# A change to a kernel

A Trainium2 kernel in raw Bass. Each change is traced through the code before it is run; then its result is given, and at the end why.

## The inputs

From the reference program:

~~~python
kernel_name = 'mk_flamingo_gated_d2_seqx_r4_aa1a4b'
~~~

The reference program's inputs, by name, type and shape:

~~~text
x: float32 [8, 112, 256]
ctx_1024: float32 [8, 375, 256]
mask_Bx1xSxS2_ik1: int32 [8, 1, 112, 375]
mask_BxSxS2_bk1: bool [8, 112, 375]
g_xattn: float32 [2]
g_ffn: float32 [2]
L0_xattn_Wq: float32 [256, 256]
L0_xattn_bq: float32 [256]
L0_xattn_Wk: float32 [256, 256]
L0_xattn_bk: float32 [256]
L0_xattn_Wv: float32 [256, 256]
L0_xattn_bv: float32 [256]
L0_xattn_Wo: float32 [256, 256]
L0_ffn_Ws1: float32 [256, 1024]
L0_ffn_bs1: float32 [1024]
L0_ffn_Ws2: float32 [512, 256]
L0_ffn_bs2: float32 [256]
L0_ffn_We1: float32 [12, 256, 1536]
L0_ffn_be1: float32 [12, 1536]
L0_ffn_We2: float32 [12, 768, 256]
L0_ffn_be2: float32 [12, 256]
L0_ffn_Wr: float32 [256, 12]
L0_ffn_br: float32 [12]
L1_xattn_Wq: float32 [256, 256]
L1_xattn_Wk: float32 [256, 256]
L1_xattn_Wv: float32 [256, 256]
L1_xattn_Wo: float32 [256, 256]
L1_ffn_Wp: float32 [256, 256]
L1_ffn_bp: float32 [256]
L1_ffn_We: float32 [8, 256, 256]
L1_ffn_be: float32 [8, 256]
L1_ffn_Vg: float32 [8, 256, 64]
~~~

## The kernel

This version passes the check below. Parts that the changes do not touch are left out, as marked.

~~~python
from contextlib import ExitStack
import concourse.bass as bass
from concourse import mybir
F32 = mybir.dt.float32
F32R = mybir.dt.float32r
BF16 = mybir.dt.bfloat16
I32 = mybir.dt.int32
U32 = mybir.dt.uint32
U8 = mybir.dt.uint8
ALU = mybir.AluOpType
ACT = mybir.ActivationFunctionType
AX = mybir.AxisListType
B = 8
S = 112
D = 256
# ... lines 16 to 21 left out
DH = D // H
# ... lines 23 to 29 left out
E0 = 12
HR = 768
HM = HR // 128
HS = 512
SM = HS // 128
TAU = 1.5
SLOT = 200
PIECE = SLOT // 2
ET = 2 * B * S // SLOT + E0
TB = 5
XROWS = ET + 2
ZR = 4
TURN, YTURN = 6, 4
THR = -(-B * S // SLOT)
E1 = 8
R1 = 64
EP = E1 // 2
# ... lines 47 to 57 left out
def constants():
# ... lines 59 to 70 left out
    c[:, C_THR:C_THR + THR] = (np.arange(THR) + 1) * SLOT
# ... lines 72 to 76 left out
def above(eng, sem, value):
    if not isinstance(value, int) or value > 0:
        eng.wait_ge(sem, value)
def hold(eng, sem, value, passed):
    if not isinstance(value, int) or value > 0:
        eng.wait_ge(sem, value)
        eng.sem_inc(passed, 1)
def pairs(eng, body, n=B // 2):
    for u in range(2):
        body(u, u)
    with eng.Fori(1, n - 1) as i:
# ... lines 88 to 93 left out
def at(ap, b):
    return ap[:, b:b + 1] if isinstance(b, int) else ap[:, bass.ds(b, 1)]
# ... lines 96 to 100 left out
class Memory:
# ... lines 102 to 104 left out
    def open_phase(self, nc):
        self.spent, self.live = self.live, (ExitStack(), [])
        stack, handles = self.live
        def sem(name):
            handles.append(stack.enter_context(nc.semaphore(name)))
            return handles[-1]
# ... lines 111 to 118 left out
def build(nc, d, phases=6):
    with ExitStack() as ctx:
        def sb(name, shape, dt=F32, stack=ctx):
            return stack.enter_context(nc.sbuf_tensor(name, shape, dt))
# ... lines 123 to 141 left out
        m.bank = [ctx.enter_context(nc.psum_tensor(f"bank{i}", [128, 512], F32)) for i in range(8)]
        m.passed = ctx.enter_context(nc.semaphore("passed"))
        m.ctx_in = [ctx.enter_context(nc.semaphore(f"ctx{u}_in")) for u in range(2)]
        m.kv_done, m.kv_copied = ctx.enter_context(nc.semaphore("kv_done")), ctx.enter_context(nc.semaphore("kv_copied"))
        m.kh_done, m.kl_done, m.v_zero = (ctx.enter_context(nc.semaphore(n)) for n in ("ctx_kh_done", "ctx_kl_done", "ctx_v_zero"))
        m.keys_out = [ctx.enter_context(nc.semaphore(f"keys{u}_out")) for u in range(2)]
        m.rows_in, m.turned, m.turned_copied = (ctx.enter_context(nc.semaphore(n)) for n in ("slots_in", "slots_turned", "slots_copied"))
        m.contexts_in = ctx.enter_context(nc.semaphore("contexts_in"))
        spent = [ap[:].rearrange("p k n -> p (k n)") for ap in (m.ws1, m.ws2)]
        m.early = [f[:, i * KD * KEYS:(i + 1) * KD * KEYS].rearrange("p (k n) -> p k n", k=KD) for f, i in ((spent[0], 0), (spent[0], 1), (spent[1], 0))]
        m.wo_in = ctx.enter_context(nc.semaphore("wo_in"))
        m.later_in = ctx.enter_context(nc.semaphore("later_in"))
# ... lines 154 to 160 stand in the diff
        silu_attention_phase(nc, d, m)
        if phases > 1:
            with ExitStack() as kv:
                m.ks = sb("ks1", [128, 2, H // 2, EVEN], F32R, kv)
                m.v = sb("v", [KW, B, KT * H // 2, 3, DH], F32, kv)
# ... lines 166 to 168 left out
                m.first_tile = sb("first_tile", [1, E0 + 2], I32, kv)
                m.first_tiles = sb("first_tiles", [1, E0 // 2], I32, kv)
                m.xg_d = nc.dram_tensor("xg", [((1 << TB) + 3) * SLOT, D], F32, kind="Internal").ap()
                m.keys_d = nc.dram_tensor("keys", [B, 2, D, KEYS], F32, kind="Internal").ap()
                m.queries_d = nc.dram_tensor("queries", [2, D, B * S], F32, kind="Internal").ap()
                m.y_d = nc.dram_tensor("y", [((1 << TB) + 1) * SLOT, D], F32, kind="Internal").ap()
# ... lines 175 to 181 stand in the diff
                soft_attention_phase(nc, d, m)
        if phases > 4:
            gated_phase(nc, d, m)
        else:
            with nc.semaphore("x_out") as x_out, nc.Block() as block:
# ... lines 187 to 192 left out
def load_expert_first(eng, d, m, e, u):
    w1_in = m.expert_in[0]
    src = d["L0_ffn_We1"][e:e + 1] if isinstance(e, int) else d["L0_ffn_We1"][bass.ds(e, 1)]
    eng.dma_start(m.w1[:, u, :, :], src.rearrange("a (k p) n -> p (a k) n", p=128)).then_inc(w1_in[u], 16)
def load_expert_rest(eng, d, m, e, u):
    def of(ap):
        return ap[e:e + 1] if isinstance(e, int) else ap[bass.ds(e, 1)]
    b1_in, w2_in = m.expert_in[1:]
    eng.dma_start(m.b1[:, u, :], of(d["be12T"]).rearrange("a p n -> (a p) n")).then_inc(b1_in[u], 16)
    eng.dma_start(m.w2[:, u, :, :], of(d["L0_ffn_We2"]).rearrange("a (k p) n -> p (a k) n", p=128)).then_inc(w2_in[u], 16)
def load_context(sp, d, m, b, u):
# ... lines 204 to 213 stand in the diff
            for t in ((0, 1) if part == 0 else (2,)):
                for k in range(KD):
                    mm = pe.matmul(bank[:KW, (t % 2) * D:(t % 2 + 1) * D], m.ctxT[:, u, k, t * KW:(t + 1) * KW],
                                   m.wv1[:, k, :], start=k == 0, stop=k == KD - 1)
        else:
            above(pe, m.kl_done, 2 * (b - 1) + part - 1)
            for k in range(KD):
                mm = pe.matmul(bank[:, 0:KEYS], m.wk1[:, k, (part - 2) * 128:(part - 1) * 128], m.ctxT[:, u, k, :],
                               start=k == 0, stop=k == KD - 1)
        mm.then_inc(m.kv_done, 1)
def project_halves(pe, m, b, banks, ch, cl, wk, wv, c_split):
    u = b % 2
    pe.wait_ge(c_split, b - 2)
    for part in range(4):
        bank = banks[part]
        if part < 2:
            pe.wait_ge(m.kv_copied, 2 * (b - 1) + part + 1)
            for t in ((0, 1) if part == 0 else (2,)):
# ... lines 232 to 237 left out
        else:
            pe.wait_ge(m.kl_done, 2 * (b - 1) + part - 1)
            n = 0
            for w, c in ((wk[0], ch), (wk[0], cl), (wk[1], ch)):
                for k in range(KD):
                    mm = pe.matmul(bank[:, 0:EVEN], w[:, k, (part - 2) * 128:(part - 1) * 128], c[u][:, k, :],
# ... lines 244 to 246 left out
def copy_context(act, m, b, banks):
# ... lines 248 to 250 left out
    for part in range(2):
        ts = slice(0, 2) if part == 0 else slice(2, 3)
        n = (ts.stop - ts.start) * D
        act.wait_ge(m.kv_done, 4 * b + part + 1)
        dst = m.v[:, b, ts.start * H // 2:ts.stop * H // 2, 0::2, :]
        act.activation(dst, banks[part][:KW, 0:n].rearrange("p (i a r) -> p i a r", a=2, r=DH), ACT.Copy).then_inc(m.kv_copied, 1)
    above(act, m.keys_out[u], 8 * (b - u))
    for k in range(KD):
        act.wait_ge(m.kv_done, 4 * b + 3 + k)
        act.activation(m.khl[:, u, 0, k, :], banks[2 + k][:, 0:KEYS], ACT.Copy).then_inc(m.kh_done, 1)
def low_context(dve, m, b, banks):
    u = b % 2
    for k in range(KD):
        dve.wait_ge(m.kh_done, KD * b + k + 1)
        dve.tensor_tensor(m.khl[:, u, 1, k, :], banks[2 + k][:, 0:KEYS], m.khl[:, u, 0, k, :].bitcast(F32),
# ... lines 266 to 288 left out
def transpose_rows(pe, m, banks, rows_done, turned, turned_copied):
    ring = len(banks)
    for t in range(B):
        pe.wait_ge(rows_done, t + 1)
        above(pe, turned_copied, t - ring + 1)
        for k in range(KD):
            mm = pe.transpose(banks[t % ring][:, k * S:(k + 1) * S], m.xn[:, t, k * 128:(k + 1) * 128], m.ident[:S, :S])
        mm.then_inc(turned, 1)
def copy_turned(act, m, banks, turned, turned_copied):
    for t in range(B):
        act.wait_ge(turned, t + 1)
        act.activation(m.xT[:, :, t * S:(t + 1) * S], banks[t % len(banks)][:, 0:KD * S].rearrange("p (k n) -> p k n", k=KD),
                       ACT.Copy).then_inc(turned_copied, 1)
def silu_attention_phase(nc, d, m):
    sem = m.open_phase(nc)
    with ExitStack() as ctx:
        def sb(name, shape, dt=F32):
            return ctx.enter_context(nc.sbuf_tensor(name, shape, dt))
# ... lines 307 to 330 left out
        q_done, qh_copied, ql_copied, qdh_done, qdl_done = (sem(n) for n in ("q_done", "qh_copied", "ql_copied", "qdh_done", "qdl_done"))
# ... lines 332 to 340 left out
        with nc.Block() as block:
            @block.sync
            def _(sp):
                sp.dma_start(wk[:], d["L0_xattn_WkT"].rearrange("(k p) n -> p k n", p=128)).then_inc(wk_in, 16)
                def context(b, u):
                    hold(sp, v_done, 2 * (b - 1), m.passed)
                    cs = d["ctxT"][b:b + 1] if isinstance(b, int) else d["ctxT"][bass.ds(b, 1)]
                    sp.dma_start(ctxT[:, u, :, :], cs.rearrange("a (k p) n -> p (a k) n", p=128)).then_inc(ctx_in[u], 16)
                    hold(sp, keep_done, b - 1, m.passed)
                    ms = d["mask0"][b:b + 1] if isinstance(b, int) else d["mask0"][bass.ds(b, 1)]
                    sp.dma_start(maskr[:, u, :, :], ms.rearrange("a (t p) q -> p (a t) q", p=KW)).then_inc(mask_in[u], 16)
                def stack_low(b, u):
                    hold(sp, kl_done, KD * (b + 1), m.passed)
# ... lines 354 to 367 left out
            def _(pool):
# ... lines 369 to 372 left out
                pool.wait_ge(ql_copied, NQ)
# ... lines 374 to 391 left out
            def _(act):
# ... lines 393 to 407 left out
                def high_keys(b, u):
                    for k in range(KD):
                        act.wait_ge(k_done, KD * b + k + 1)
                        for a in range(2):
                            rows = slice(64 * a, 64 * a + 64)
                            ins = act.activation(ks[rows, u, 2 * k + a, :], m.bank[3 + k][rows, 0:KEYS], ACT.Identity, bias=bk[rows, k:k + 1])
                        ins.then_inc(kh_done, 1)
                def spread_high(b, u):
                    above(act, score_done, C * (b - 1))
                    q = q2[:, 0, :, b * S:(b + 1) * S] if isinstance(b, int) else q2[:, 0, :, bass.ds(b * S, S)]
# ... lines 418 to 420 left out
                def spread_low(b, u, js):
                    if js[0] == 0:
                        hold(act, score_done, C * (b - 1), m.passed)
                    q = q2[:, 1, :, b * S:(b + 1) * S] if isinstance(b, int) else q2[:, 1, :, bass.ds(b * S, S)]
# ... lines 425 to 430 left out
                for n in range(2 * NQ):
                    act.wait_ge(q_done, n + 1)
                    act.activation(q2[:, 0, n % NQ, (n // NQ) * 4 * S:(n // NQ + 1) * 4 * S], m.bank[n % 3][:, 0:4 * S],
                                   ACT.Identity, bias=bq[:, n % NQ:n % NQ + 1]).then_inc(qh_copied, 1)
                    if n == NQ - 1:
                        act.wait_ge(qh_copied, NQ)
                        spread_high(0, 0)
                def silu_batch(b, u):
                    for c in range(C):
# ... lines 440 to 443 left out
                        if c == KT - 1 and not known(b, B - 1):
                            if known(b, 0):
                                act.wait_ge(ql_copied, 2 * NQ)
# ... lines 447 to 453 left out
            def _(dve):
# ... lines 455 to 471 left out
                def low_keys(b, u):
                    for k in range(KD):
                        dve.wait_ge(kh_done, KD * b + k + 1)
                        for a in range(2):
                            rows = slice(64 * a, 64 * a + 64)
# ... lines 477 to 482 left out
                for n in range(2 * NQ):
                    if n == NQ:
                        copy_values(0, 0)
                    dve.wait_ge(qh_copied, n + 1)
                    half = slice((n // NQ) * 4 * S, (n // NQ + 1) * 4 * S)
                    dve.scalar_tensor_tensor(out=q2[:, 1, n % NQ, half], in0=m.bank[n % 3][:, 0:4 * S], scalar=bq[:, n % NQ:n % NQ + 1],
                                             in1=q2[:, 0, n % NQ, half].bitcast(F32), op0=ALU.add, op1=ALU.subtract).then_inc(ql_copied, 1)
# ... lines 490 to 515 left out
            def _(pe):
# ... lines 517 to 538 left out
                for n in range(2 * NQ):
# ... lines 540 to 545 left out
                    above(pe, ql_copied, n - 2)
# ... lines 547 to 550 left out
                    mm.then_inc(q_done, 1)
                pe.wait_ge(m.wo_in, 16)
                def scores(b, u, g):
# ... lines 554 to 557 left out
                    for t in range(KT):
                        c = g * KT + t
                        if known(b, 0) and c < 3:
                            pe.wait_ge(ql_copied, (7, 8, 8)[c])
                        above(pe, silu_done, C * b + c - 2)
                        for part in range(2):
                            mm = pe.matmul(m.bank[c % 3][:KW, 0:4 * S], ks[:, u, g, t * KW:(t + 1) * KW],
                                           qd[:, u, part, g, :, :], start=part == 0, stop=part == 1)
# ... lines 566 to 604 left out
def route_phase(nc, d, m):
    sem = m.open_phase(nc)
    wr, br, ws1, bs1, ws2, bs2, ys, wts, pos, xg_d = m.wr, m.br, m.ws1, m.bs1, m.ws2, m.bs2, m.ys, m.wts, m.pos, m.xg_d
    with ExitStack() as ctx:
        def sb(name, shape, dt=F32):
            return ctx.enter_context(nc.sbuf_tensor(name, shape, dt))
        zeros = sb("zeros", [PIECE, ZR * D])
# ... lines 612 to 617 left out
        gap, ex, den = sb("gap", [S, B]), sb("ex", [S, B]), sb("den", [S, B])
# ... lines 619 to 623 left out
        over, tiles = sb("over", [128, E0, THR]), sb("tiles", [128, E0])
        low, start, end = sb("low", [128, E0, E0]), sb("start", [128, E0]), sb("end", [128, E0])
        base, picked, posf = sb("base", [S, B, E0]), sb("picked", [S, 2, B, E0]), sb("posf", [S, 2, B])
        zero_done, zero_out, scattered = sem("rzero_done"), sem("rzero_out"), sem("scattered")
        row_stat, row_mv, row_dev, row_rstd, rows_done, turned, turned_copied = (sem("r" + n) for n in
# ... lines 629 to 635 stand in the diff
        with nc.Block() as block:
            @block.sync
            def _(sp):
                load_expert_first(sp, d, m, 0, 0)
                load_expert_rest(sp, d, m, 0, 0)
                sp.wait_ge(zero_done, 1)
                xz = xg_d[SLOT:(XROWS + 1) * SLOT, :].rearrange("(c p r) n -> c p (r n)", p=PIECE, r=ZR)
                for c in range(2 * XROWS // ZR):
                    sp.dma_start(xz[c], zeros[:]).then_inc(zero_out, 16)
                load_expert_first(sp, d, m, 1, 1)
                load_expert_rest(sp, d, m, 1, 1)
                for b in range(2):
# ... lines 648 to 665 stand in the diff
                for t in range(B):
                    for c in range(2):
                        pool.indirect_dma_start(out=xg_d, out_offset=bass.IndirectOffsetOnAxis(ap=pos[:, c, t:t + 1], axis=0),
                                                in_=m.xn[:, t, :], in_offset=None).then_inc(scattered, 16)
                pool.wait_ge(scattered, 16 * 2 * B)
            @block.scalar
            def _(act):
# ... lines 673 to 677 left out
                act.activation(ex[:], gap[:], ACT.Exp).then_inc(ex_done, 1)
# ... lines 679 to 685 left out
            def _(dve):
                count = [0]
                def then(ins):
                    ins.then_inc(step, 1)
                    count[0] += 1
                    dve.wait_ge(step, count[0])
# ... lines 692 to 698 left out
                dve.memset(run[:, 0, :], float(SLOT)).then_inc(both_done, 1)
# ... lines 700 to 719 left out
                then(dve.tensor_scalar(den[:], ex[:], 1.0, None, ALU.add))
                then(dve.reciprocal(wts[:, 0, :], den[:]))
                then(dve.tensor_tensor(wts[:, 1, :], ex[:], wts[:, 0, :], ALU.mult))
# ... lines 723 to 733 left out
                then(dve.tensor_tensor(end[:], start[:], tiles[:], ALU.add))
                then(dve.tensor_tensor(base[:], m.bank[7][:S, 128:128 + B * E0].rearrange("p (t e) -> p t e", t=B),
                                       run[:S, 0:B, :], ALU.add))
                then(dve.scalar_tensor_tensor(out=base[:], in0=spread_over(start[:S, :], 1, B), scalar=float(SLOT), in1=base[:],
                                              op0=ALU.mult, op1=ALU.add))
                then(dve.tensor_tensor(picked[:], hot[:], spread_over(base[:], 1, 2), ALU.mult))
                then(dve.tensor_reduce(posf[:], picked[:], AX.X, ALU.add))
                dve.tensor_copy(pos[:], posf[:]).then_inc(pos_done, 1)
                hidden_rows(1)
# ... lines 743 to 749 stand in the diff
                for n in range(2, 2 * SM):
                    hidden_rows(n)
                for t in range(B):
                    dve.wait_ge(y_done, t + 1)
                    dve.tensor_tensor(ys[:, t, :], m.bank[t % 2][:S, 0:D], bs2[:], ALU.add).then_inc(y_copied, 1)
            @block.tensor
            def _(pe):
                def second_values():
                    pe.wait_ge(m.ctx_in[1], 16)
                    for part in range(2):
                        if part == 1:
                            pe.wait_ge(m.kv_copied, 1)
                        for t in ((0, 1) if part == 0 else (2,)):
                            for k in range(KD):
                                mm = pe.matmul(banks1[part][:KW, (t % 2) * D:(t % 2 + 1) * D], m.ctxT[:, 1, k, t * KW:(t + 1) * KW],
# ... lines 765 to 773 left out
                project_context(pe, m, 0, m.bank[2:6])
# ... lines 775 to 783 left out
                def hidden(n):
                    above(pe, act_done, n - 1)
                    half, part = n // SM, n % SM
                    for a in range(2):
                        for k in range(KD):
                            mm = pe.matmul(m.bank[2 + 2 * (n % 2) + a][:, 0:4 * S],
                                           ws1[:, k, (a * SM + part) * 128:(a * SM + part + 1) * 128],
# ... lines 791 to 812 left out
def load_slots(eng, m, j):
    rows = m.xg_d[(j + 1) * SLOT:(j + 2) * SLOT, :] if isinstance(j, int) else m.xg_d[bass.ds(j * SLOT + SLOT, SLOT), :]
    eng.dma_start(m.xg[:], rows.rearrange("(a p) n -> p a n", p=PIECE)).then_inc(m.rows_in, 16)
def turn_slots(pe, m, j):
    pe.wait_ge(m.rows_in, 16 * j + 16)
    above(pe, m.turned_copied, j)
    for k in range(KD):
        for a in range(2):
            mm = pe.transpose(m.bank[TURN][:, k * SLOT + a * PIECE:k * SLOT + (a + 1) * PIECE], m.xg[:, a, k * 128:(k + 1) * 128],
                              m.ident[:PIECE, :PIECE])
    mm.then_inc(m.turned, 1)
def copy_turned_slots(act, m, j):
    act.wait_ge(m.turned, j + 1)
    act.activation(m.xgT[:], m.bank[TURN][:, 0:KD * SLOT].rearrange("p (k n) -> p k n", k=KD), ACT.Copy).then_inc(m.turned_copied, 1)
    load_slots(act, m, j + 1)
def expert_phase(nc, d, m):
    sem = m.open_phase(nc)
    with ExitStack() as ctx:
        def sb(name, shape, dt=F32):
# ... lines 832 to 837 stand in the diff
        yT_copied, y_turned = sem("eyT_copied"), sem("ey_turned")
        w1_in, b1_in, w2_in = m.expert_in
        m.y_out = y_out
        def experts(eng, expert, tile, after=None):
            def pair(i, more):
                three = eng.value_load(m.first_tiles[0:1, bass.ds(i, 1)], min_val=0, max_val=(1 << 3 * TB) - 1)
                bounds = [three & (1 << TB) - 1, (three >> TB) & (1 << TB) - 1, three >> 2 * TB]
                for u in range(2):
                    expert(i, u)
                    with eng.Fori(bounds[u], bounds[u + 1]) as j:
# ... lines 848 to 850 left out
            with eng.Fori(0, E0 // 2 - 1) as i:
                pair(i, True)
            pair(E0 // 2 - 1, False)
        with nc.Block() as block:
            @block.sync
            def _(sp):
                sp.sem_inc(y_out, 16)
# ... lines 858 to 861 left out
                def store(j, u):
                    hold(sp, y_copied, j + 1, m.passed)
                    sp.dma_start(m.y_d[bass.ds(j * SLOT, SLOT), :].rearrange("(a p) n -> p a n", p=PIECE), y[:]).then_inc(y_out, 16)
                def rest(i, u, end):
                    hold(sp, yT_copied, end + 1, m.passed)
                    load_expert_rest(sp, d, m, 2 * i + u + 2, u)
# ... lines 868 to 879 stand in the diff
                for t in range(B):
                    pool.wait_ge(m.shared_added, t + 1)
                    pool.tensor_tensor(m.x[:, t, :], m.ys[:, t, :], m.x[:, t, :], ALU.add).then_inc(m.shared_added, 1)
                for b in range(2):
                    pool.wait_ge(m.keys_out[b], 16)
                    for c in range(4):
                        pool.wait_ge(m.turned_copied, 4 * b + c + 2)
# ... lines 887 to 892 stand in the diff
                    for c in range(C):
                        act.wait_ge(g_done, C * j + c + 1)
                        act.wait_ge(act_done, C * j + c + 1)
                        for i in range(2):
                            ins = act.activation(gel[:, c, i, :], m.bank[2 * c + 1][:, i * SLOT:(i + 1) * SLOT], ACT.Gelu,
# ... lines 898 to 900 left out
                experts(act, lambda i, u: hold(act, b1_in[u], 16 * i + 16, m.passed), gelus,
                        lambda i, u, end: load_expert_first(act, d, m, 2 * i + u + 2, u))
                end = act.value_load(m.first_tile[0:1, E0:E0 + 1], min_val=1, max_val=ET)
                hold(act, m.rows_in, 16 * end + 32, m.passed)
            @block.vector
            def _(dve):
                dve.sem_inc(act_done, C)
                def rows(j):
                    dve.wait_ge(y_turned, j + 1)
                    dve.wait_ge(y_out, 16 * j + 16)
                    dve.tensor_copy(y[:], m.bank[YTURN][:PIECE, 0:2 * D].rearrange("p (a n) -> p a n", a=2)).then_inc(y_copied, 1)
                def multiply(j, u):
                    rows(j)
                    for c in range(C):
# ... lines 915 to 917 left out
                        for i in range(2):
                            ins = dve.scalar_tensor_tensor(out=act_e[:, 2 * c + i, :], in0=m.bank[2 * c][:, i * SLOT:(i + 1) * SLOT],
# ... lines 920 to 923 left out
                    dve.tensor_tensor(yT[:], m.bank[7][:, 0:KD * SLOT].rearrange("p (k n) -> p k n", k=KD),
                                      spread_over(m.b1[:, u, 2 * HM:2 * HM + KD], 2, SLOT), ALU.add).then_inc(yT_copied, 1)
                def biases(i, u):
                    hold(dve, b1_in[u], 16 * i + 16, m.passed)
                experts(dve, biases, multiply)
                rows(dve.value_load(m.first_tile[0:1, E0:E0 + 1], min_val=1, max_val=ET))
            @block.tensor
            def _(pe):
                pe.sem_inc(y_done, 1)
                def turn_back(j):
                    pe.wait_ge(yT_copied, j + 1)
                    for o in range(KD):
                        for a in range(2):
                            mm = pe.transpose(m.bank[YTURN][:PIECE, a * D + o * 128:a * D + (o + 1) * 128], yT[:, o, a * PIECE:(a + 1) * PIECE],
                                              m.ident)
                    mm.then_inc(y_turned, 1)
                def tile(j, u):
                    pe.wait_ge(m.turned_copied, j + 1)
                    for c in range(C):
# ... lines 943 to 945 left out
                        for a, done in ((1, g_done), (0, h_done)):
                            for i in range(2):
                                part = a * HM + 2 * c + i
                                for k in range(KD):
                                    mm = pe.matmul(m.bank[2 * c + a][:, i * SLOT:(i + 1) * SLOT], m.w1[:, u, k, part * 128:(part + 1) * 128],
# ... lines 951 to 955 left out
                    for k in range(HM):
                        if k % 2 == 0:
                            pe.wait_ge(act_done, C * (j + 1) + k // 2 + 1)
                        for o in range(KD):
                            mm = pe.matmul(m.bank[7][:, o * SLOT:(o + 1) * SLOT], m.w2[:, u, k, o * 128:(o + 1) * 128], act_e[:, k, :],
                                           start=k == 0 and o == 0, stop=k == HM - 1 and o == KD - 1)
                    mm.then_inc(y_done, 1)
                def weights(i, u):
                    pe.wait_ge(w1_in[u], 16 * i + 16)
# ... lines 965 to 970 stand in the diff
    with ExitStack() as ctx:
        def sb(name, shape, dt=F32):
            return ctx.enter_context(nc.sbuf_tensor(name, shape, dt))
        ks = m.ks
        qs = sb("qs1", [128, 2, KD, B * S], F32R)
# ... lines 976 to 985 left out
        least = sb("least", [S, PR])
        rsum, rinv = sb("hsum", [S, 2, H]), sb("hinv", [S, 2, H])
        rT = m.xe_last[:H, 0:2 * S].rearrange("p (u n) -> p u n", u=2)
        got = [sem(f"got{t}") for t in range(B)]
# ... lines 990 to 996 stand in the diff
        bias_done, score_done, max_done, exp_done = (sem(n + "1") for n in
            ("bias_done", "score_done", "max_done", "exp_done"))
        pT_done, pT_copied, pTa_copied, pv_done = sem("pT_done1"), sem("pT_copied1"), sem("pTa_copied1"), sem("pv_done1")
        rinv_done, rT_done, rT_copied, rb_done, norm_done = (sem(n + "1") for n in
# ... lines 1001 to 1012 left out
        first = [flat[1][:, q * 4 * S:(q + 1) * 4 * S] for q in range(EP)]
        second = [flat[0][:, KD * E1 * R1:KD * E1 * R1 + 4 * S], m.xe_last[:]] + [
            ap[:].rearrange("p k n -> p (k n)")[:, 0:4 * S] for ap in (m.wk1, m.wv1)]
        m.xe = [first, second]
# ... lines 1017 to 1024 left out
        HB = B // 2
# ... lines 1026 to 1028 left out
        ch, cl = ([qs[:, a, :, u * 4 * S:u * 4 * S + EVEN] for u in range(2)] for a in range(2))
# ... lines 1030 to 1032 left out
        def wait_probs_copied(eng, b, h):
            if h < 0:
                b, h = b - 1, h + H
            if isinstance(b, int) and b < 0:
                return
            if h in AH:
                eng.wait_ge(pTa_copied, len(AH) * b + AH.index(h) + 1)
            else:
# ... lines 1041 to 1047 stand in the diff
                    first = 32 * c + DH * a
                    eng.dma_start(qd[first:first + DH, u, a::2, :].bitcast(F32), rows[a]).then_inc(landed, 16)
        with nc.Block() as block:
            @block.sync
            def _(sp):
                def read_keys(b):
                    u = b % 2
                    sp.wait_ge(m.keys_out[u], 8 * (b - u) + 16)
                    for c in range(4):
                        sp.dma_start(ks[32 * c:32 * c + 32, u, :, 0:KEYS].bitcast(F32),
                                     m.keys_d[b, c % 2].rearrange("(i r) n -> r i n", r=32)).then_inc(ks_in[u], 16)
                def read_mask(b):
# ... lines 1060 to 1070 stand in the diff
                sp.wait_ge(got[0], 32)
                for b in range(2):
# ... lines 1073 to 1084 stand in the diff
                    read_queries(sp, b, range(4), qd_in[b % 2])
                    read_mask(b)
                sp.wait_ge(m.kv_done, 4 * B)
                sp.dma_start(m.vg, d["VgT"].rearrange("(k p) n -> p k n", p=128)).then_inc(vg_in, 16)
                for q in range(EP - 1):
# ... lines 1090 to 1092 left out
            def _(pool):
                for u in range(2):
                    for part in (ch, cl):
                        pool.memset(part[u][:, :, KEYS:EVEN].bitcast(F32), 0.0).then_inc(even_zero, 1)
                end = pool.value_load(m.first_tile[0:1, E0:E0 + 1], min_val=1, max_val=ET)
                hold(pool, m.y_out, 16 * end + 32, m.passed)
                for t in range(B):
                    for c in range(2):
                        pool.indirect_dma_start(out=yg[:, c, t, :], out_offset=None, in_=m.y_d[0:(ET + 2) * SLOT, :],
                                                in_offset=bass.IndirectOffsetOnAxis(ap=m.pos[:, c, t:t + 1], axis=0)).then_inc(got[t], 16)
# ... lines 1103 to 1115 left out
                pool.wait_ge(ql_copied, 2 * KD)
# ... lines 1117 to 1124 left out
            def _(act):
                def half_rows_deviations(half):
                    act.wait_ge(row_mv, HB * (half + 1))
                    ts = slice(HB * half, HB * (half + 1))
                    act.activation(m.dev[:, ts], m.mv[:, ts, 1], ACT.Sqrt, bias=m.const[:S, C_EPS:C_EPS + 1]).then_inc(row_dev, 1)
                def half_turned(half):
                    for t in range(HB * half, HB * (half + 1)):
# ... lines 1132 to 1134 left out
                def high_queries(half):
                    for k in range(KD):
                        act.wait_ge(q_done, KD * half + k + 1)
                        act.activation(qs[:, 0, k, half * 4 * S:(half + 1) * 4 * S], qbank[k][:, 0:4 * S], ACT.Copy).then_inc(qh_copied, 1)
# ... lines 1139 to 1193 left out
                def half_deviations(half):
                    act.wait_ge(mv2, HB * (half + 1))
                    ts = slice(HB * half, HB * (half + 1))
                    act.activation(m.dev[:, ts], m.mv[:, ts, 1], ACT.Sqrt, bias=m.const[:S, C_EPS:C_EPS + 1]).then_inc(dev2, 1)
                half_deviations(0)
                for half in range(2):
                    for t in range(HB * half, HB * (half + 1)):
# ... lines 1201 to 1210 left out
            def _(dve):
# ... lines 1212 to 1220 left out
                def normalise_half(half):
                    dve.wait_ge(row_dev, half + 1)
                    ts = slice(HB * half, HB * (half + 1))
                    dve.reciprocal(m.rstd[:, ts], m.dev[:, ts]).then_inc(row_rstd, 1)
                    dve.wait_ge(row_rstd, half + 1)
                    for t in range(HB * half, HB * (half + 1)):
                        dve.tensor_scalar(m.xn[:, t, :], m.x[:, t, :], m.mv[:, t, 0:1], m.rstd[:, t:t + 1],
                                          ALU.subtract, ALU.mult).then_inc(rows_done, 1)
                def low_queries(half):
                    for k in range(KD):
                        dve.wait_ge(qh_copied, KD * half + k + 1)
                        cols = slice(half * 4 * S, (half + 1) * 4 * S)
                        dve.tensor_tensor(qs[:, 1, k, cols], qbank[k][:, 0:4 * S], qs[:, 0, k, cols].bitcast(F32),
                                          ALU.subtract).then_inc(ql_copied, 1)
# ... lines 1235 to 1252 left out
                add_rows(3)
                low_context(dve, m, 5, m.bank[2:6])
                low_halves(7)
                normalise_half(0)
                add_rows(4)
# ... lines 1258 to 1265 stand in the diff
                def maximum(b, u, h):
                    n = H * b + h
                    above(dve, exp_done, n - PR + 1)
                    dve.wait_ge(score_done, n + 1)
                    dve.tensor_tensor_reduce(sm[:, n % PR, :], m.bank[n % 3][:S, 0:KEYS], bias[:, u, :], -SCALE, FAR,
# ... lines 1271 to 1315 left out
                def half_stats(half):
                    dve.wait_ge(x_done, B if half else HB)
                    for t in range(HB * half, HB * (half + 1)):
                        dve.bn_stats(m.stat[:, t, :], m.x[:, t, :]).then_inc(stat2, 1)
                    for t in range(HB * half, HB * (half + 1)):
                        dve.wait_ge(stat2, t + 1)
                        dve.bn_aggr(m.mv[:, t, :], m.stat[:, t, :]).then_inc(mv2, 1)
                def half_rows(half):
                    dve.wait_ge(dev2, half + 1)
                    ts = slice(HB * half, HB * (half + 1))
                    dve.reciprocal(m.rstd[:, ts], m.dev[:, ts]).then_inc(rstd2, 1)
                    dve.wait_ge(rstd2, half + 1)
                    for t in range(HB * half, HB * (half + 1)):
                        dve.tensor_scalar(m.xn[:, t, :], m.x[:, t, :], m.mv[:, t, 0:1], m.rstd[:, t:t + 1],
                                          ALU.subtract, ALU.mult).then_inc(rows2, 1)
                def low_rows(half):
                    for t in range(HB * half, HB * (half + 1)):
                        dve.wait_ge(turned2_copied, t + 1)
                        cols = slice(t * S, (t + 1) * S)
                        dve.tensor_tensor(m.xTl[:, :, cols], m.bank[t % 2][:, 0:KD * S].rearrange("p (k n) -> p k n", k=KD),
                                          m.xTh[:, :, cols].bitcast(F32), ALU.subtract).then_inc(turned2_low, 1)
                def make_gram():
                    dve.wait_ge(gram_zero, 1)
                    dve.wait_ge(g_done, 2)
                    for a in range(2):
                        rows = slice(64 * a, 64 * a + 64)
# ... lines 1342 to 1356 left out
            def _(pe):
                def turn_rows(half):
                    for t in range(HB * half, HB * (half + 1)):
# ... lines 1360 to 1364 left out
                def project_queries(half):
                    pe.wait_ge(turned_copied, HB * (half + 1))
                    above(pe, ql_copied, KD * half)
                    for c in range(KD):
                        for k in range(KD):
# ... lines 1370 to 1376 stand in the diff
                    project_halves(pe, m, b, m.bank[2:6], ch, cl, wks, wvs, c_split)
                turn_rows(0)
                project_queries(0)
                project_halves(pe, m, 7, m.bank[2:6], ch, cl, wks, wvs, c_split)
                turn_rows(1)
                project_queries(1)
                pe.wait_ge(ql_copied, 2 * KD)
# ... lines 1384 to 1435 left out
                def batch(b, u):
                    first = known(b, 0)
                    for h in range(H):
                        scores(b, u, h)
                        if h >= TL or not first:
                            turn_probs(b if h >= TL else b - 1, (h - TL) % H)
                        if h in (1, 5) and not first:
# ... lines 1443 to 1445 left out
                        if not first:
# ... lines 1447 to 1461 left out
                def products(first):
                    for q in range(first, first + 2):
# ... lines 1464 to 1471 left out
                for half in range(2):
                    for t in range(HB * half, HB * (half + 1)):
# ... lines 1474 to 1480 left out
                        if t == HB + 1:
# ... lines 1482 to 1487 left out
                    pe.wait_ge(turned2_low, HB * (half + 1))
# ... lines 1489 to 1502 left out
    half, q = n // EP, n % EP
# ... lines 1504 to 1507 left out
    half, q = n // EP, n % EP
    dve.wait_ge(m.u_done, n + 1)
    dve.tensor_tensor(m.xe[half][q], m.bank[4 + n % 4][:, 0:4 * S], m.xe[half][q], ALU.mult).then_inc(m.z_done, 1)
def gated_phase(nc, d, m):
    sem = m.open_phase(nc)
    with ExitStack() as ctx:
        def sb(name, shape, dt=F32):
            return ctx.enter_context(nc.sbuf_tensor(name, shape, dt))
# ... lines 1516 to 1526 left out
        gap, ex, rw = sb("gap1", [S, B, E1]), sb("ex1", [S, B, E1]), sb("rw", [S, B, E1])
# ... lines 1528 to 1530 left out
        cnt, none = sb("cnt", [S, 1]), sb("none", [S, 1])
# ... lines 1532 to 1536 left out
        wp_in, we_in = sem("wp_in"), sem("we_in")
# ... lines 1538 to 1544 left out
        step, res_done, r2_done = sem("gate_step"), sem("res_done"), sem("r2_done")
        hot_done, both2_done, rwt_done, x_based = (sem(n) for n in ("hot_done", "both2_done", "rwt_done", "x_based"))
        out_done = [sem("out_done0"), sem("out_done1")]
        def part(q):
            return slice(q * (E1 * D // EP), (q + 1) * (E1 * D // EP))
# ... lines 1550 to 1552 left out
        with nc.Block() as block:
            @block.sync
            def _(sp):
                sp.dma_start(we_last[:], d["WeT"].rearrange("(k p) n -> p k n", p=128)[:, :, part(EP - 1)]).then_inc(we_in, 16)
                sp.dma_start(wp[:], d["WpT"].rearrange("(k p) n -> p k n", p=128)).then_inc(wp_in, 16)
                sp.wait_ge(bb_zero, 1)
                for first in (0, EB, 32, 32 + EB):
                    sp.dma_start(bb[first:first + E1, :], d["L1_ffn_be"]).then_inc(bb_in, 16)
                    sp.dma_start(bb[first + E1:first + EB, :], d["L1_ffn_bp"].partition_broadcast(1)).then_inc(bb_in, 16)
# ... lines 1562 to 1567 left out
            def _(pool):
# ... lines 1569 to 1576 left out
                for q in range(EP):
                    for k in range(KD):
                        pool.wait_ge(weh_done, KD * q + k + 1)
                        pool.tensor_tensor(wel[:, k, part(q)], we[q][:, k, :], weh[:, k, part(q)].bitcast(F32), ALU.subtract).then_inc(low_done, 1)
# ... lines 1581 to 1599 left out
            def _(act):
# ... lines 1601 to 1603 left out
                def high_expert(q):
                    for k in range(KD):
                        act.activation(weh[:, k, part(q)], we[q][:, k, :], ACT.Copy).then_inc(weh_done, 1)
                def norms(half):
                    for t in range(4 * half, 4 * half + 4):
                        act.activation(junk[:, t, :], m.xn[:, t, :], ACT.Square, accum_out=norm2[:, t:t + 1]).then_inc(norm_done, 1)
                high_expert(0)
# ... lines 1611 to 1624 stand in the diff
                    act.wait_ge(wT_done, half + 1)
                    act.activation(w64T[:, 4 * half:4 * half + 4, :], m.bank[0][:64, 0:4 * S].rearrange("p (t n) -> p t n", t=4),
                                   ACT.Copy).then_inc(wT_copied, 1)
                for t in range(B):
                    act.wait_ge(base_done, t // 2 * 2 + 2)
                    act.activation(based[:, t, :], base(t), ACT.Copy, scale=m.gates[:S, 3:4]).then_inc(base_copied, 1)
            @block.vector
            def _(dve):
                count = [0]
                def then(ins):
                    ins.then_inc(step, 1)
                    count[0] += 1
                    dve.wait_ge(step, count[0])
# ... lines 1638 to 1641 left out
                for half in range(2):
                    ts = slice(4 * half, 4 * half + 4)
# ... lines 1644 to 1654 left out
                then(dve.tensor_reduce(rsum[:], ex[:], AX.X, ALU.add))
                then(dve.reciprocal(rinv[:], rsum[:]))
                then(dve.tensor_tensor(rw[:], ex[:], spread_over(rinv[:], 2, E1), ALU.mult))
# ... lines 1658 to 1671 left out
                then(dve.tensor_scalar(none[:], cnt[:], 0.0, None, ALU.is_equal))
                dve.wait_ge(hot_done, 2)
                then(dve.scalar_tensor_tensor(out=mask[:], in0=hot[:, 0, :, :], scalar=none[:, 0:1], in1=over[:],
# ... lines 1675 to 1705 left out
            def _(pe):
# ... lines 1707 to 1725 left out
                def experts(i):
# ... lines 1727 to 1731 left out
                    for xs, ws in ((xTh, weh), (xTh, wel), (xTl, weh)):
                        for k in range(KD):
                            mm = pe.matmul(ebank[i % 5][:S, :], xs[:, k, t * S:(t + 1) * S], ws[:, k, part(q)],
# ... lines 1735 to 1819 left out
~~~

## The check

Each version is built for the chip and then run in the instruction-level simulator with its race detector on. The run must end, and the outputs must be finite and agree with the reference within bounds. A version can fail by a data race, a semaphore race, a deadlock, NaN or inf, wrong values, a read of memory that it has not written, or a refusal by the build. The simulator fills memory that was never written with NaN and refuses most reads of bytes that still belong to an earlier tile.

## Change 1, to the kernel above

~~~diff
--- before.py
+++ after.py
@@ -154,7 +154,6 @@
         m.pad_zero, m.ks_first, m.qd_first = (ctx.enter_context(nc.semaphore(n)) for n in ("ks_pad_zero", "ks_first", "qd1_first"))
         m.u_done, m.z_done = ctx.enter_context(nc.semaphore("gram_done")), ctx.enter_context(nc.semaphore("gram_summed"))
         m.early_in = ctx.enter_context(nc.semaphore("we_early_in"))
-        m.none_out = ctx.enter_context(nc.semaphore("none_out"))
         m.shared_added = ctx.enter_context(nc.semaphore("shared_added"))
         m.expert_in = [[ctx.enter_context(nc.semaphore(f"{n}{u}_in")) for u in range(2)] for n in ("w1_", "b1_", "w2_")]
         m.ident = m.const[:, C_ID:C_ID + 128]
@@ -175,7 +174,6 @@
                 with ExitStack() as ex:
                     m.w1, m.w2 = sb("w1", [128, 2, KD, 2 * HR], F32, ex), sb("w2", [128, 2, HM, D], F32, ex)
                     m.b1 = sb("b1", [128, 2, 2 * HM + KD], F32, ex)
-                    m.none = sb("no_rows", [PIECE, 2 * D], F32, ex)
                     m.xg, m.xgT = sb("xg_rows", [PIECE, 2, D], F32, ex), sb("xgT", [128, KD, SLOT], F32, ex)
                     route_phase(nc, d, m)
                     expert_phase(nc, d, m)
@@ -204,10 +202,10 @@
     hold(sp, m.kv_done, 4 * (b - 1), m.passed)
     src = d["ctxT"][b:b + 1] if isinstance(b, int) else d["ctxT"][bass.ds(b, 1)]
     sp.dma_start(m.ctxT[:, u, :, :], src.rearrange("a (k p) n -> p (a k) n", p=128)).then_inc(m.ctx_in[u], 16)
-def project_context(pe, m, b, banks):
+def project_context(pe, m, b, banks, parts=range(4)):
     u = b % 2
     pe.wait_ge(m.ctx_in[u], 8 * (b - u) + 16)
-    for part in range(4):
+    for part in parts:
         bank = banks[part]
         if part < 2:
             above(pe, m.kv_copied, 2 * (b - 1) + part + 1)
@@ -629,7 +627,7 @@
             ("row_stat", "row_mv", "row_dev", "row_rstd", "rows_done", "turned", "turned_copied"))
         logit_done, gap_done, ex_done, both_done, count_done, pos_done = (sem(n) for n in
             ("logit_done", "gap_done", "ex_done", "both_done", "count_done", "pos_done"))
-        step, tiles_done, none_done = sem("route_step"), sem("tiles_done"), sem("none_done")
+        step = sem("route_step")
         h_done, gelu_done, act_done, y_done, y_copied = (sem(n) for n in
             ("sh_done", "sgelu_done", "sact_done", "sy_done", "sy_copied"))
         banks1 = [m.bank[i] for i in (6, 2, 4, 5)]
@@ -648,18 +646,11 @@
                     store_keys(sp, m, b)
                 sp.wait_ge(scattered, 16 * 2 * B)
                 load_slots(sp, m, 0)
-                sp.wait_ge(none_done, 1)
-                sp.wait_ge(tiles_done, 1)
-                end = sp.value_load(m.first_tile[0:1, E0:E0 + 1], min_val=1, max_val=ET)
-                with sp.Fori(end, ET + 1) as j:
-                    sp.dma_start(m.y_d[bass.ds(j * SLOT + SLOT, SLOT), :].rearrange("(p a) n -> p (a n)", p=PIECE),
-                                 m.none[:]).then_inc(m.none_out, 16)
             @block.gpsimd
             def _(pool):
                 m.clear_spent(pool)
                 pool.memset(m.v[:, :, :, 1, :], 0.0).then_inc(m.v_zero, 1)
                 pool.memset(m.ks[:, :, :, KEYS:EVEN].bitcast(F32), 0.0).then_inc(m.pad_zero, 1)
-                pool.memset(m.none[:], 0.0).then_inc(none_done, 1)
                 pool.memset(zeros[:], 0.0).then_inc(zero_done, 1)
                 pool.wait_ge(zero_out, 16 * (2 * XROWS // ZR))
                 pool.wait_ge(pos_done, 1)
@@ -743,7 +734,6 @@
                 then(dve.tensor_copy(m.first_tile[:, 0:E0], start[0:1, :]))
                 then(dve.tensor_copy(m.first_tile[:, E0:E0 + 1], end[0:1, E0 - 1:E0]))
                 then(dve.tensor_scalar(m.first_tile[:, E0 + 1:E0 + 2], end[0:1, E0 - 1:E0], -1.0, float(ET + 1), ALU.mult, ALU.add))
-                dve.sem_inc(tiles_done, 1)
                 then(dve.scalar_tensor_tensor(out=three[:], in0=start[0:1, 1::2], scalar=float(1 << TB), in1=start[0:1, 0::2], op0=ALU.mult, op1=ALU.add))
                 then(dve.scalar_tensor_tensor(out=three[:], in0=end[0:1, 1::2], scalar=float(1 << 2 * TB), in1=three[:], op0=ALU.mult, op1=ALU.add))
                 then(dve.tensor_copy(m.first_tiles[:], three[:]))
@@ -832,6 +822,8 @@
             return ctx.enter_context(nc.sbuf_tensor(name, shape, dt))
         C = HM // 2
         gel, act_e = sb("gel_e", [128, C, 2, SLOT]), sb("act_e", [128, HM, SLOT])
+        none = sb("no_rows", [PIECE, 2 * D])
+        none_done, none_out = sem("none_done"), sem("none_out")
         yT, y = sb("y_turned", [128, KD, SLOT]), sb("y_rows", [PIECE, 2, D])
         g_done, h_done, gelu_done, act_done, y_done, y_copied, y_out = (sem("e" + n) for n in
             ("g_done", "h_done", "gelu_done", "act_done", "y_done", "y_copied", "y_out"))
@@ -868,12 +860,11 @@
                 experts(sp, lambda i, u: None, store, rest)
                 end = sp.value_load(m.first_tile[0:1, E0:E0 + 1], min_val=1, max_val=ET)
                 store(end, 0)
-                spare = sp.value_load(m.first_tile[0:1, E0 + 1:E0 + 2], min_val=1, max_val=ET + 1)
-                hold(sp, m.none_out, 16 * spare, m.passed)
             @block.gpsimd
             def _(pool):
                 m.clear_spent(pool)
                 pool.memset(yT[:], 0.0).then_inc(yT_copied, 1)
+                pool.memset(none[:], 0.0).then_inc(none_done, 1)
                 for t in range(B):
                     pool.tensor_scalar(m.ys[:, t, :], m.ys[:, t, :], m.gates[:S, 2:3], None, ALU.mult).then_inc(m.shared_added, 1)
                 pool.tensor_scalar(m.wts[:], m.wts[:], m.gates[:S, 2:3], None, ALU.mult).then_inc(m.shared_added, 1)
@@ -887,6 +878,12 @@
                         pool.dma_start(m.ks[32 * c:32 * c + 32, b, :, 0:KEYS].bitcast(F32),
                                        m.keys_d[b, c % 2].rearrange("(i r) n -> r i n", r=32)).then_inc(m.ks_first, 16)
                 pool.wait_ge(m.ks_first, 128)
+                pool.wait_ge(none_done, 1)
+                end = pool.value_load(m.first_tile[0:1, E0:E0 + 1], min_val=1, max_val=ET)
+                with pool.Fori(end, ET + 1) as j:
+                    pool.dma_start(m.y_d[bass.ds(j * SLOT + SLOT, SLOT), :].rearrange("(p a) n -> p (a n)", p=PIECE), none[:]).then_inc(none_out, 16)
+                spare = pool.value_load(m.first_tile[0:1, E0 + 1:E0 + 2], min_val=1, max_val=ET + 1)
+                pool.wait_ge(none_out, 16 * spare)
             @block.scalar
             def _(act):
                 def gelus(j, u):
@@ -965,6 +962,7 @@
                     hold(pe, w2_in[u], 16 * i + 16, m.passed)
                 experts(pe, weights, tile)
                 turn_back(pe.value_load(m.first_tile[0:1, E0:E0 + 1], min_val=1, max_val=ET))
+                project_context(pe, m, 2, m.bank[2:6], range(2))
     m.close_phase()
 def soft_attention_phase(nc, d, m):
     sem = m.open_phase(nc)
@@ -990,7 +988,8 @@
         added = sem("added")
         row_stat, row_mv, row_dev, row_rstd, rows_done, turned, turned_copied = (sem(n + "1") for n in
             ("row_stat", "row_mv", "row_dev", "row_rstd", "rows_done", "turned", "turned_copied"))
-        q_done, qh_copied, ql_copied, queries_out = (sem(n + "1") for n in ("q_done", "qh_copied", "ql_copied", "queries_out"))
+        q_done, qh_copied, ql_copied = (sem(n + "1") for n in ("q_done", "qh_copied", "ql_copied"))
+        queries_out = [sem(f"queries{i}_out") for i in range(3)]
         qd_zero = sem("qd_zero1")
         ks_in, qd_in = [sem("ks1_in0"), sem("ks1_in1")], [sem("qd1_in0"), sem("qd1_in1")]
         mask_in = [sem("mask1_in0"), sem("mask1_in1")]
@@ -1041,7 +1040,7 @@
                 eng.wait_ge(pT_copied, (H - len(AH)) * b + len([i for i in range(h + 1) if i not in AH]))
         def read_queries(eng, b, parts, landed):
             u = b % 2
-            eng.wait_ge(queries_out, 16 * (b // HB + 1))
+            eng.wait_ge(queries_out[min(b // 2, 2)], 16)
             for c in parts:
                 rows = m.queries_d[c // 2, :, b * S:(b + 1) * S].rearrange("(i a r) n -> a r i n", a=2, r=DH)
                 for a in range(2):
@@ -1060,11 +1059,11 @@
                     u = b % 2
                     above(sp, bias_done, b - 1)
                     sp.dma_start(maskr[:, u, :], d["mask1"][b]).then_inc(mask_in[u], 16)
-                def store_queries(half):
+                def store_queries(half, first, end):
                     sp.wait_ge(ql_copied, KD * (half + 1))
-                    cols = slice(half * 4 * S, (half + 1) * 4 * S)
+                    cols = slice(first * S, end * S)
                     sp.dma_start(m.queries_d.rearrange("a (k p) n -> p (a k) n", p=128)[:, :, cols],
-                                 qs[:].rearrange("p a k n -> p (a k) n")[:, :, cols].bitcast(F32)).then_inc(queries_out, 16)
+                                 qs[:].rearrange("p a k n -> p (a k) n")[:, :, cols].bitcast(F32)).then_inc(queries_out[first // 2], 16)
                 sp.wait_ge(c_split, 1)
                 sp.dma_start(m.ctxT[:, 1, :, :], d["ctxT"][7].rearrange("(k p) n -> p k n", p=128)).then_inc(m.ctx_in[1], 16)
                 store_keys(sp, m, 2)
@@ -1073,12 +1072,13 @@
                     read_mask(b)
                 for b in range(3, 7):
                     store_keys(sp, m, b)
-                store_queries(0)
+                store_queries(0, 0, 2)
                 sp.wait_ge(qd_zero, 1)
                 read_queries(sp, 0, (0, 1), qd_in[0])
+                store_queries(0, 2, 4)
                 read_queries(sp, 1, range(4), qd_in[1])
                 store_keys(sp, m, 7)
-                store_queries(1)
+                store_queries(1, 4, 8)
                 for b in range(2, B):
                     sp.wait_ge(score_done, H * (b - 1))
                     read_keys(b)
@@ -1258,8 +1258,8 @@
                 low_context(dve, m, 6, m.bank[2:6])
                 add_rows(5)
                 add_rows(6)
+                low_queries(0)
                 add_rows(7)
-                low_queries(0)
                 normalise_half(1)
                 low_context(dve, m, 7, m.bank[2:6])
                 low_queries(1)
@@ -1370,7 +1370,7 @@
                             mm = pe.matmul(qbank[c][:, 0:4 * S], m.wq1[:, k, c * 128:(c + 1) * 128],
                                            m.xT[:, k, half * 4 * S:(half + 1) * 4 * S], start=k == 0, stop=k == KD - 1)
                         mm.then_inc(q_done, 1)
-                project_context(pe, m, 2, m.bank[2:6])
+                project_context(pe, m, 2, m.bank[2:6], range(2, 4))
                 pe.wait_ge(w_split, 2)
                 pe.wait_ge(even_zero, 4)
                 for b in range(3, 7):
@@ -1611,14 +1611,14 @@
                 norms(0)
                 high_expert(1)
                 copy_sums(0)
+                high_expert(2)
                 norms(1)
                 copy_sums(1)
-                high_expert(2)
+                act.wait_ge(we_in, 16)
+                high_expert(3)
                 act.wait_ge(r2_done, 1)
                 act.activation(res[:], r2[:], ACT.Sqrt).then_inc(res_done, 1)
                 act.activation(warm[:], norm2[:, 0:1], ACT.Exp, scale=0.0)
-                act.wait_ge(we_in, 16)
-                high_expert(3)
                 act.wait_ge(gap_done, 1)
                 act.activation(ex[:], gap[:], ACT.Exp, scale=-1.0).then_inc(ex_done, 1)
                 for half in range(2):
~~~

### Trace

1. The diff in order.
   - `m.none_out` and `m.none` go.
   - `project_context` gains `parts`.
   - Route drops `tiles_done`, `none_done`, the sync loop that zeroes spare `y_d` tiles, and its memset.
   - Expert gains `none` [PIECE, 512] fp32, `none_done`, `none_out`. The sync wait on `m.none_out` goes, and gpsimd gets the memset, zero loop and wait.
   - PE ends expert with parts 0, 1 of context 2 (banks 2, 3). Soft does parts 2, 3.
   - `queries_out` becomes three semaphores and the first store splits in two.
   - DVE runs `low_queries(0)` before `add_rows(7)`.
   - Gated: `high_expert(2)` and `high_expert(3)` move up on ACT.

2. Space and names. `none` is 512 × 4 = 2048 bytes per partition. It leaves the `ex` stack, live in both phases, and enters expert only. Expert's sum is therefore unchanged and route's falls by 2 KiB. Semaphores live in soft with expert's spent ones: −1 persistent, +2 expert, +2 soft, so +3. The printed names stay far below the 256 that the Trainium skill gives.

3. Who writes `none` before its first read? `pool.memset(none[:], 0.0).then_inc(none_done, 1)`, then `pool.wait_ge(none_done, 1)` ahead of the loop. The route block has ended, and its reads of `zeros` were waited for by `zero_out`. The source is written, under that name, before the first DMA.

4. The loop by numbers. ET = 1792 // 200 + 12 = 20. With end = 14, j runs 14..20: seven DMAs to rows (j+1)·200, from 3000 to 4399. `spare` = 21 − 14 = 7, so the wait is for 112 = 7 × 16. With end = 20 there is one DMA, rows 4200..4399, and a wait for 16. `first_tile[E0+1]` is still written in route as ET + 1 − end. `y_d` has 33·200 = 6600 rows, so nothing leaves it.

5. Do these DMAs meet sync's stores? `store(j, u)` writes rows j·200, and the last, `store(end, 0)`, writes 2800..2999 for end = 14. The first zero tile starts at 3000: disjoint. The loop shares one semaphore among its DMAs, against which the Trainium skill warns for intermediate values. Here only the full total is awaited, after all are issued. Soft's gather of `y_d[0:4400]` follows that wait and the block end, and waits `m.y_out` for the stores. Every gathered row is written. The `tiles_done` wait guarded only the removed sync `value_load`; expert reads `first_tile` one block later.

6. Can gpsimd stall before the loop? Its largest earlier tile wait is `turned_copied` ≥ 4 + 3 + 2 = 9, already present, and it does not depend on the new loop. Nothing printed in expert waits for the loop in turn.

7. PE's addition in expert. b = 2, u = 0: `m.ctx_in[0]` ≥ 32. Part 0 waits `kv_copied` ≥ 3 and part 1 waits ≥ 4. These are context 1's value copies, which ACT makes in `copy_context` before its key copies, and route's sync runs `store_keys` for b = 0, 1. Expert's gpsimd also waits `m.keys_out[1]`. Context 2's load is in left-out lines. Soft's sync, printed from its definitions to the context 7 load, does not issue it, and its gpsimd opens with memsets. The load belongs earlier, and `load_context` for b = 2 needs only `kv_done` ≥ 4, met in route.

8. Are banks 2 and 3 free? In `tile`, they are c = 1 with a = 0 and a = 1. DVE reads bank 2 to make `act_e[2], act_e[3]`, and ACT reads bank 3 for the gelu. PE's last tile waits `act_done` up to C·(j+1) + 3, all three chunks. The final `turn_back` then waits `yT_copied` ≥ end + 1. DVE's read of bank 2 is thus complete. ACT's read of bank 3 precedes the multiply through `gelu_done`; that wait is left out but not altered. What still runs is DVE's `rows(end)` on bank YTURN = 4. Parts 0, 1 never touch bank 4; parts 2, 3, on banks 4 and 5, stay in soft. The split avoids a PSUM collision.

9. Counts of `kv_done`. After contexts 0 and 1 it is 8. Expert adds 9 and 10, soft adds 11 and 12. `copy_context(2)` waits 9, 10, 11, 12 in that order. Its reads come in soft, where PE begins with parts 2, 3 at `kl_done` ≥ 3 and 4. Those banks keep their values across the block end, and no printed PE write intervenes.

10. The queries. The stores increment `[first // 2]`: 0, 1, 2 for tiles 0–1, 2–3, 4–7. Reads wait `[min(b // 2, 2)]`: b = 0, 1 → 0; b = 2, 3 → 1; b = 4..7 → 2. Each semaphore gets one store and value 16. The parts of tile 0 read elsewhere use the same helper. Tile 1's read waits `[0]`, which covers columns S..2S. Does the second store race with reuse of `qs`? Sync waits `[1]` at b = 2 before going on. `ch[0]` aliases columns 0..EVEN, yet the high queries follow `q_done`, issued after `project_halves(6)`. DVE's low part precedes both stores through `ql_copied` ≥ 2, which the second keeps.

11. DVE's reorder. `low_queries(0)` waits `qh_copied` 1, 2. These need `q_done`, thus `turned_copied` ≥ 4 (rows 0..3, normalised before) and `project_halves(6)`, whose `kl_done` waits reach `low_context(5)`. Both are ahead on DVE. Could ACT stand at `row_mv` ≥ 8 in `half_rows_deviations(1)` before `high_queries(0)`? That would need `add_rows(7)` and close a cycle. ACT's call order is left out. The old DVE sequence `low_queries(0)`, `normalise_half(1)` fits high queries first, but the printed lines do not settle it. `low_queries(0)` writes `qs`, and the printed normalising reads `m.x`, so data does not collide.

12. Gated ACT. `high_expert(2)` had no wait directly before it, only `copy_sums(1)`; its data comes from the early loads, whose waits are in unchanged lines. `high_expert(3)` keeps `we_in` ≥ 16 ahead of it, and sync issues that load first with no wait. `weh_done` still rises 2, 4, 6, 8 in q order, as gpsimd's `KD * q + k + 1` requires. `r2_done` now comes after, and nothing in `high_expert` needs it.

13. Weighing. No certain fault appears. The riskiest new access is PE writing banks 2, 3 at expert's end, closed by the `act_done` waits and `pe.wait_ge(yT_copied, j + 1)`. The leading doubt is a deadlock from ACT's unseen order around `low_queries(0)`, followed by a left-out use of the old `queries_out`. The forecast is a pass.

Verdict before the run: it passes the check (chance of passing: 77 in 100).

### Result

The version passed the check.

## Why change 1 passed

A near version failed with a semaphore race:

~~~text
SemaphoreRace: SP (I-3754) waits for semaphore $222 queries_out1 >= 32, which can be met by SP (I-3733) (incremented it to 32) and also by SP (I-3746) (incremented it to 48): on hardware the wait may pass after either.
~~~

From that version to this one:

~~~diff
--- before.py
+++ after.py
@@ -989,5 +989,6 @@
         row_stat, row_mv, row_dev, row_rstd, rows_done, turned, turned_copied = (sem(n + "1") for n in
             ("row_stat", "row_mv", "row_dev", "row_rstd", "rows_done", "turned", "turned_copied"))
-        q_done, qh_copied, ql_copied, queries_out = (sem(n + "1") for n in ("q_done", "qh_copied", "ql_copied", "queries_out"))
+        q_done, qh_copied, ql_copied = (sem(n + "1") for n in ("q_done", "qh_copied", "ql_copied"))
+        queries_out = [sem(f"queries{i}_out") for i in range(3)]
         qd_zero = sem("qd_zero1")
         ks_in, qd_in = [sem("ks1_in0"), sem("ks1_in1")], [sem("qd1_in0"), sem("qd1_in1")]
@@ -1040,5 +1041,5 @@
         def read_queries(eng, b, parts, landed):
             u = b % 2
-            eng.wait_ge(queries_out, 16 * min(b // 2 + 1, 3))
+            eng.wait_ge(queries_out[min(b // 2, 2)], 16)
             for c in parts:
                 rows = m.queries_d[c // 2, :, b * S:(b + 1) * S].rearrange("(i a r) n -> a r i n", a=2, r=DH)
@@ -1063,5 +1064,5 @@
                     cols = slice(first * S, end * S)
                     sp.dma_start(m.queries_d.rearrange("a (k p) n -> p (a k) n", p=128)[:, :, cols],
-                                 qs[:].rearrange("p a k n -> p (a k) n")[:, :, cols].bitcast(F32)).then_inc(queries_out, 16)
+                                 qs[:].rearrange("p a k n -> p (a k) n")[:, :, cols].bitcast(F32)).then_inc(queries_out[first // 2], 16)
                 sp.wait_ge(c_split, 1)
                 sp.dma_start(m.ctxT[:, 1, :, :], d["ctxT"][7].rearrange("(k p) n -> p k n", p=128)).then_inc(m.ctx_in[1], 16)
@@ -1258,6 +1259,6 @@
                 add_rows(5)
                 add_rows(6)
+                low_queries(0)
                 add_rows(7)
-                low_queries(0)
                 normalise_half(1)
                 low_context(dve, m, 7, m.bank[2:6])
~~~

The easiest place to break was the split store of the queries. `store_queries(0, 0, 2)`, `store_queries(0, 2, 4)` and `store_queries(1, 4, 8)` are three DMAs on sync. The read of tile 0 waits for the first before the second is issued. No query wait for the second comes until tile 2, after the third is issued.

The near version counted all three on one semaphore and waited for `16 * min(b // 2 + 1, 3)`, which is 32 at b = 2. The message says that `queries_out1 >= 32` can be met by the increment to 32 or by the one to 48. It names no source lines; likely these are the second store, the third store and tile 2's read.

`queries_out[first // 2]` now sends the stores to semaphores 0, 1 and 2. `eng.wait_ge(queries_out[min(b // 2, 2)], 16)` then has exactly one store that can satisfy it. The rule behind the message: an increment that a wait did not count, and that could still meet it in place of one that it counted, must be ordered after the wait or after the increments that the wait counted. The DMA page of the Trainium skill agrees: with two DMAs in flight on one semaphore, engine completions of the later can fill the earlier's count. The near version on a chip: not run.

In the kernel before the change, one semaphore sufficed: store 0 was awaited at 16 by tile 0's read before store 1 was issued, and 32 was the final total.

The trace in hindsight. The forecast was right. Step 10 decided it: one store and value 16 per semaphore, with reads mapped 0, 1 → 0; 2, 3 → 1; 4..7 → 2. It did not say that a shared count would have failed. Step 7 placed context 2's load in left-out lines, step 8 leaned on a left-out `gelu_done` wait, and step 11 left ACT's call order open. In the simulator the pass settles step 11's deadlock doubt, the presence of context 2's load, and step 13's doubt about a left-out use of the old `queries_out`.

To carry over. When a DMA store is split and its parts count on one semaphore, check for each intermediate total that is awaited whether a later part, not ordered after that wait or after the parts counted in that total, could meet the wait in place of a counted one; if so, give that part its own semaphore, put a wait before its issue, or await only the full total.
